# A change to a kernel

A Trainium2 kernel in Tile. Each change is traced through the code before it is run; then its result is given, and at the end why.

## The inputs

From the reference program:

~~~python
kernel_name = 'mk_decoder_postln_d4_seqx_r8_9a095b'
~~~

The reference program's inputs, by name, type and shape:

~~~text
x: float32 [16, 128, 128]
ctx_1024: float32 [16, 128, 128]
mask_BxSxS2_ik1: int32 [16, 128, 128]
mask_BxS2_if1: int32 [16, 128]
L0_attn_W_ih: float32 [80, 128]
L0_attn_W_hh: float32 [80, 20]
L0_attn_b_ih: float32 [80]
L0_attn_b_hh: float32 [80]
L0_attn_W_mu: float32 [3, 20]
L0_attn_b_mu: float32 [3]
L0_attn_W_sig: float32 [1, 20]
L0_attn_b_sig: float32 [1]
L0_xattn_Wq: float32 [128, 128]
L0_xattn_bq: float32 [128]
L0_xattn_Wk: float32 [128, 128]
L0_xattn_bk: float32 [128]
L0_xattn_Wv: float32 [128, 128]
L0_xattn_bv: float32 [128]
L0_xattn_Wo: float32 [128, 128]
L0_xattn_bo: float32 [128]
L0_ffn_g_info: float32 [12, 2, 128]
L0_ffn_W_qkv: float32 [128, 384]
L0_ffn_W_proj: float32 [128, 128]
L0_ffn_b_proj: float32 [128]
L1_attn_Wqkv: float32 [384, 128]
L1_attn_bqkv: float32 [384]
L1_attn_Wout: float32 [128, 128]
L1_attn_bout: float32 [128]
L1_attn_gamma: float32 [128]
L1_attn_beta: float32 [128]
L1_xattn_Wq: float32 [128, 128]
L1_xattn_bq: float32 [128]
L1_xattn_Wk: float32 [128, 128]
L1_xattn_bk: float32 [128]
L1_xattn_Wv: float32 [128, 128]
L1_xattn_bv: float32 [128]
L1_ffn_ln1_g: float32 [128]
L1_ffn_ln1_b: float32 [128]
L1_ffn_w1: float32 [512, 128]
L1_ffn_b1: float32 [512]
L1_ffn_ln2_g: float32 [512]
L1_ffn_ln2_b: float32 [512]
L1_ffn_w2: float32 [128, 512]
L1_ffn_b2: float32 [128]
L2_attn_q_w1: float32 [128, 512]
L2_attn_q_b1: float32 [512]
L2_attn_q_w2: float32 [512, 128]
L2_attn_q_b2: float32 [128]
L2_attn_k_w1: float32 [128, 512]
L2_attn_k_b1: float32 [512]
L2_attn_k_w2: float32 [512, 128]
L2_attn_k_b2: float32 [128]
L2_attn_v_w1: float32 [128, 512]
L2_attn_v_b1: float32 [512]
L2_attn_v_w2: float32 [512, 128]
L2_attn_v_b2: float32 [128]
L2_attn_proj_w: float32 [128, 128]
L2_attn_proj_b: float32 [128]
L2_xattn_Wq: float32 [128, 128]
L2_xattn_bq: float32 [128]
L2_xattn_Wk: float32 [128, 128]
L2_xattn_bk: float32 [128]
L2_xattn_Wv: float32 [128, 128]
L2_xattn_bv: float32 [128]
L2_xattn_Wo: float32 [128, 128]
L2_xattn_bo: float32 [128]
L2_ffn_ln1_g: float32 [128]
L2_ffn_ln1_b: float32 [128]
L2_ffn_w1: float32 [512, 128]
L2_ffn_b1: float32 [512]
L2_ffn_ln2_g: float32 [512]
L2_ffn_ln2_b: float32 [512]
L2_ffn_w2: float32 [128, 512]
L2_ffn_b2: float32 [128]
L3_attn_Wq: float32 [128, 128]
L3_attn_bq: float32 [128]
L3_attn_Wk: float32 [128, 8]
L3_attn_bk: float32 [8]
L3_attn_Wv: float32 [128, 8]
L3_attn_bv: float32 [8]
L3_attn_Wo: float32 [128, 128]
L3_attn_bo: float32 [128]
L3_xattn_ln_m_g: float32 [128]
L3_xattn_ln_m_b: float32 [128]
L3_xattn_ln_l_g: float32 [128]
L3_xattn_ln_l_b: float32 [128]
L3_xattn_Wq: float32 [128, 1024]
L3_xattn_Wkv: float32 [128, 2048]
L3_xattn_Wout: float32 [1024, 128]
L3_ffn_Wg: float32 [8, 128]
L3_ffn_W1: float32 [8, 512, 128]
L3_ffn_b1: float32 [8, 512]
L3_ffn_Wo: float32 [128, 256]
L3_ffn_bo: float32 [128]
~~~

## The kernel

This version passes the check below. Parts that the changes do not touch are left out, as marked.

~~~python
import numpy as _np
import concourse.bass as bass
import concourse.tile as tile
from concourse import mybir
from contextlib import ExitStack
F32 = mybir.dt.float32
F32R = mybir.dt.float32r
BF16 = mybir.dt.bfloat16
I32 = mybir.dt.int32
AF = mybir.ActivationFunctionType
ALU = mybir.AluOpType
AX = mybir.AxisListType
PSUM = bass.MemoryType.PSUM
DRAM = bass.MemoryType.DRAM
B, S, D, H, DK = 16, 128, 128, 16, 8
NG, GB = 4, 4
NT = GB * S
EPS = 1e-5
N2, N3, N4, N8 = 4, 2, 2, 2
NR, NV = 11, 4
RING = {"M": "01", "E": "23"}
SKEW = 3.0
SKEW2 = 6.0
BIG = 1e30
MAGIC = 12582912.0
NH1 = 18
_PERM = _np.array([(2 * hp + j) * DK + d for j in range(2) for d in range(DK) for hp in range(8)])
def _vpad(w):
    return _np.concatenate([w, _np.zeros((w.shape[0], 16), w.dtype)], axis=1)
def _blocks(w):
    k, n = w.shape
    return w.reshape(k // 128, 128, n).transpose(1, 0, 2).reshape(128, -1)
_ROT = _np.array([2, 3, 0, 1])
def layout(i):
    W = {}
# ... lines 36 to 54 left out
    W["l3a"] = _np.concatenate([i["L3_attn_Wq"][:, _PERM], i["L3_attn_Wq"][:, rot],
                                i["L3_attn_Wk"][:, dk], i["L3_attn_Wk"][:, rk],
                                _vpad(_np.tile(i["L3_attn_Wv"], (1, H))), i["L3_attn_Wo"]], 1)
# ... lines 58 to 63 left out
    cols = [("l0x_bq", i["L0_xattn_bq"][_PERM]), ("l0x_bk", i["L0_xattn_bk"][_PERM]),
# ... lines 65 to 71 left out
            ("l3a_bk", i["L3_attn_bk"][dk]), ("l3a_bkr", i["L3_attn_bk"][rk]), ("l3a_bv", _np.tile(i["L3_attn_bv"], H)),
# ... lines 73 to 95 left out
    W = {k: c(v) for k, v in W.items()}
# ... lines 97 to 101 left out
    C = _np.ones((128, S), f)
# ... lines 103 to 117 left out
    K = {"id": _np.eye(128, dtype=f),
# ... lines 119 to 130 left out
    W["k16"] = c(_np.tile(((t + 1) / f(128))[None], (16, 1)).astype(f))
# ... lines 132 to 142 left out
class Decoder:
    def __init__(self, ctx, tc, ap, meta):
        self.ctx, self.tc, self.nc, self.ap, self.meta = ctx, tc, tc.nc, ap, meta
        nc = self.nc
        P = lambda n, bufs=1, **k: ctx.enter_context(tc.tile_pool(name=n, bufs=bufs, **k))
        self.cp = P("const")
        self.xp = P("x", 6)
# ... lines 150 to 152 left out
        self.ps = P("ps", 8, space=PSUM)
        self.rr = 0
        self.set = 0
        self.done = {}
        self.held = {}
        self.ks = {}
        self.nring = {}
        self.nvp = 0
        self.rot = 0
        cp = self.cp
        kt = cp.tile([128, ap["konst"].shape[1]], F32, name="kt")
        nc.sync.dma_start(kt, ap["konst"])
        self.k = {n: kt[:, o:o + w] for n, (o, w) in meta["konst"].items()}
        self.ident = self.k["id"]
        self.identb = cp.tile([128, 128], BF16, name="identb")
        nc.vector.tensor_copy(self.identb, self.ident)
        self.half = cp.tile([128, 16], F32, name="half")
        nc.vector.memset(self.half, -0.5)
        self.onesf = cp.tile([128, 128], F32, name="onesf")
        nc.vector.memset(self.onesf, 1.0)
        self.onesb = cp.tile([1, 128], BF16, name="onesb")
        nc.vector.memset(self.onesb, 1.0)
        self.cols = cp.tile([128, ap["cols"].shape[1]], F32, name="cols")
# ... lines 176 to 178 left out
        dram = lambda n, sh, dt=BF16: self.dp.tile(sh, dt, name=n, bufs=1)
        self.dram = dram
        self.Dq = [dram(f"Dq{n}", [8, 128, NT]) for n in range(NG)]
        self.Dk = [dram(f"Dk{n}", [8, 128, NT]) for n in range(NG)]
        self.Dk7 = [dram(f"Dl{n}", [8, 128, NT]) for n in range(NG)]
        for v, Ds in ((0.0, self.Dq), (1.0, self.Dk + self.Dk7)):
            o = self.T2([128, NT], "fill", BF16)
            nc.vector.memset(o, v)
            for Dt in Ds:
                for s in (6, 7):
                    nc.sync.dma_start(Dt[s], o)
        self.vp = [cp.tile([128, NH1, 32], F32, name=f"vp{n}") for n in range(NV)]
        for n in range(NV):
            nc.gpsimd.memset(self.vp[n], 0.0)
            for h in range(NH1):
                w = 3 if h == 15 else 1
                nc.gpsimd.memset(self.vp[n][:, h, 24 + h % 3:24 + h % 3 + w], 1.0)
    def T2(self, shape, name, dt=F32):
        return self.wk.tile(shape, dt, name=name, tag=f"T2_{self.set}", bufs=N2)
    def T3(self, shape, name, dt=F32):
        return self.wk.tile(shape, dt, name=name, tag=f"T3_{self.set}", bufs=N3)
    def T4(self, shape, name, dt=F32):
        return self.wk.tile(shape, dt, name=name, tag=f"T4_{self.set}", bufs=N4)
    def T8(self, shape, name, dt=F32):
        return self.wk.tile(shape, dt, name=name, tag=f"T8_{self.set}", bufs=N8)
    def S(self, shape, name, dt=F32, bufs=1):
        return self.sm.tile(shape, dt, name=name, tag=f"{name}_{self.set}", bufs=bufs)
    def bank(self, name="bk", dt=F32, which=None):
        h = self.held.get(self.set)
        if which is None:
            which = "o"
            if h:
                self.rot += 1
                which = "o" if self.rot % (len(RING[h]) + 1) == 0 else h
        tag = f"own{self.set}"
        if which != "o":
            r = RING.get(which) or which
            n = self.nring[which] = self.nring.get(which, 0) + 1
            tag = "ring" + r[n % len(r)]
        return self.ps.tile([128, 512 if dt == F32 else 1024], dt, name=name, tag=tag, bufs=1)
    def acquire(self, which="ME"):
        assert self.set not in self.held
        while True:
            for w in which:
                if w not in self.held.values():
                    self.held[self.set] = w
                    return w
            yield 0.5
    def release(self):
        del self.held[self.set]
    def row(self, n):
        if n not in self._rows:
            o, w = self.meta["rows"][n]
            t = self.cp.tile([128, w], F32, name="r_" + n, tag="R1", bufs=NR)
            self.nc.sync.dma_start(t, self.ap["rows"][:, o:o + w].to_broadcast([128, w]))
            self._rows[n] = t
        return self._rows[n]
    def wide_row(self, n):
        o, w = self.meta["rows"][n]
        t = self.T2([128, w], "r_" + n)
        self.nc.sync.dma_start(t, self.ap["rows"][:, o:o + w].to_broadcast([128, w]))
        return t
    def col(self, n, p=128):
        c = self.meta["cols"][n]
        return self.cols[:p, c:c + 1]
    def scaled_col(self, n, s):
        if n not in self.scol:
            t = self.cp.tile([128, 1], F32, name="sc_" + n)
            self.nc.vector.tensor_scalar(t, self.col(n), s, None, ALU.mult)
            self.scol[n] = t
        return self.scol[n]
    def load(self, src, shape, name, T, dt=F32):
        t = T(shape, name, F32 if dt == F32R else dt)
        self.nc.sync.dma_start(t, src)
        return t.bitcast(F32R) if dt == F32R else t
    def wait(self, n):
        while n not in self.done:
            yield 0.25
        return self.done[n]
    def evac(self, out, in_, eng=None):
        if eng is None:
            self.rr += 1
            eng = "sv"[self.rr % 2]
        if eng == "s":
            self.nc.scalar.copy(out, in_)
        else:
            self.nc.vector.tensor_copy(out, in_)
    def pmul(self, out, in_, s):
        self.nc.gpsimd.tensor_scalar(out, in_, s, 0.0, ALU.mult, ALU.add)
    def psub(self, out, a, b):
        self.nc.gpsimd.tensor_tensor(out, a, b, ALU.subtract)
    def padd(self, out, a, b):
        self.nc.gpsimd.tensor_tensor(out, a, b, ALU.add)
    def transpose4(self, x, eng=None, out=None, dt=F32):
        nc = self.nc
        pt = self.bank("ptr", dt)
        for b in range(GB):
            nc.tensor.transpose(pt[:, b * S:(b + 1) * S], x[:, b, :], self.ident if dt == F32 else self.identb)
        if out is None:
            out = self.T2([128, NT], "xT", dt)
        self.evac(out, pt[:, :NT], eng)
        return out
    def bias_x(self, x, row):
        xb = self.xp.tile([128, GB, D], F32, name="xb", tag=f"xb{self.set}", bufs=1)
        r = self.row(row) if isinstance(row, str) else row
        self.padd(xb, x, r.unsqueeze(1).to_broadcast([128, GB, D]))
        return xb
    def stats(self, z, n=GB):
        nc = self.nc
        st = self.S([128, n, 6], "st")
        mv = self.S([128, n, 2], "mv")
        for b in range(n):
            nc.vector.bn_stats(st[:, b, :], z[:, b, :])
        for b in range(n):
            nc.vector.bn_aggr(mv[:, b, :], st[:, b, :])
        rs = self.S([128, n], "rs")
        nm = self.S([128, n], "nm")
        nc.gpsimd.tensor_scalar(rs, mv[:, :, 1], 1.0, EPS, ALU.mult, ALU.add)
        nc.gpsimd.tensor_tensor(rs, rs, self.half[:, :n], ALU.pow)
        nc.gpsimd.tensor_scalar(nm, mv[:, :, 0], -1.0, 0.0, ALU.mult, ALU.add)
        return nm, rs
    def norm(self, out, z, nm, rs, n=GB):
        for b in range(n):
            self.nc.gpsimd.tensor_scalar(out[:, b, :], z[:, b, :], nm[:, b:b + 1], rs[:, b:b + 1], ALU.add, ALU.mult)
    def post_ln(self, z):
        x = self.xp.tile([128, GB, D], F32, name="x", tag=f"x{self.set}", bufs=1)
        self.norm(x, z, *self.stats(z))
        return x
    def resid(self, ps, xb):
        z = self.T2([128, GB, D], "z")
        self.nc.vector.tensor_tensor(z, ps, xb, ALU.add)
        return self.post_ln(z)
    def split3(self, f, ps=None, bias=None, scale=None):
        nc = self.nc
        P3 = self.T3([128, 3, NT], "P3", BF16)
        r = self.T2([128, NT], "r3")
        if f is not None:
            nc.vector.tensor_copy(P3[:, 0, :], f)
            self.psub(r, f, P3[:, 0, :])
        elif bias is not None:
            nc.scalar.activation(P3[:, 0, :], ps, AF.Identity, bias=bias)
            nc.vector.scalar_tensor_tensor(r, ps, bias, P3[:, 0, :], ALU.add, ALU.subtract)
        else:
            nc.scalar.activation(P3[:, 0, :], ps, AF.Copy, scale=scale)
            nc.vector.scalar_tensor_tensor(r, ps, scale, P3[:, 0, :], ALU.mult, ALU.subtract)
        self.pmul(P3[:, 1, :], r, 1.0)
        self.psub(P3[:, 2, :], r, P3[:, 1, :])
        return P3
    def to_dram(self, P3, which, Dt):
        nc = self.nc
        if which == "q":
            for lo, n, o in ((0, 3, 0), (0, 2, 3), (0, 1, 5)):
                nc.sync.dma_start(Dt[o:o + n].rearrange("s p t -> p s t"), P3[:, lo:lo + n, :])
        else:
            for part, n, o in ((0, 3, 0), (1, 2, 3), (2, 1, 5)):
                nc.sync.dma_start(Dt[o:o + n].rearrange("s p t -> p s t"),
                                  P3[:, part:part + 1, :].to_broadcast([128, n, NT]))
    def from_dram(self, Dt):
        st = self.T8([128, 8, NT], "stk", BF16)
        for j in range(2):
            self.nc.sync.dma_start(st[64 * j:64 * j + 64].rearrange("p h t -> p (h t)"),
                                   Dt.rearrange("s (j d hp) t -> j s d (hp t)", j=2, d=DK)[j])
        return st
    def row_max(self, qs, ks, K=48, add=None):
        nc = self.nc
        mx = self.S([128, GB, 2, 8], "mx")
        yield from self.acquire("M")
        for b in range(GB):
            t = slice(b * S, b * S + S)
            for i in range(2):
                pj = [self.bank("psm") for _ in range(2)]
                if add is not None:
                    for ps in pj:
                        nc.tensor.matmul(ps, self.identb, add[b].unsqueeze(1).to_broadcast([128, 4, S]), start=True, stop=True)
                for u in range(4):
                    hp = 4 * i + u
                    for j in range(2):
                        nc.tensor.matmul(pj[j][:, u * S:(u + 1) * S], qs[64 * j:64 * j + 64, hp, t], ks[64 * j:64 * j + 64, hp, t],
                                         start=add is None, stop=True, skip_group_check=True)
                for j in range(2):
                    nc.vector.tensor_reduce(mx[:, b, j, 4 * i:4 * i + 4], pj[j].rearrange("p (h k) -> p h k", h=4), AX.X, ALU.max, negate=True)
            yield 2.5
        self.release()
        mc = self.S([128, GB, 2, 2, 8], "mc", BF16)
        nc.vector.tensor_copy(mc[:, :, :, 0, :], mx)
        nc.vector.tensor_tensor(mc[:, :, :, 1, :], mx, mc[:, :, :, 0, :], ALU.subtract)
        pt = self.bank("ptm", BF16)
        for b in range(GB):
            nc.tensor.transpose(pt[:32, b * S:(b + 1) * S], mc[:, b].rearrange("p j e h -> p (j e h)"), self.identb)
        mt = self.T2([32, NT], "mt", BF16)
        self.evac(mt, pt[:32, :NT])
        Dm = self.dp.tile([32, NT], BF16, name="Dm", tag=f"Dm{self.set}", bufs=1)
        nc.sync.dma_start(Dm, mt)
        for j in range(2):
            nc.sync.dma_start(qs[64 * j + K:64 * j + K + 2].rearrange("p h t -> p (h t)"),
                              Dm.rearrange("(j e h) t -> j e (h t)", j=2, e=2)[j])
        yield 7
    def exp_half(self, b, i, qs, ks, add=None, post=None):
        nc = self.nc
        t = slice(b * S, b * S + S)
        pT = self.T4([128, 8, S], "pT")
        pv = pT.rearrange("p (h j) q -> p h j q", j=2)
        for j in range(2):
            ps = self.bank("pss", which="E")
            if add is not None:
                nc.tensor.matmul(ps, self.identb, add[b].unsqueeze(1).to_broadcast([128, 4, S]), start=True, stop=True)
            for u in range(4):
                hp = 4 * i + u
                nc.tensor.matmul(ps[:, u * S:(u + 1) * S], ks[64 * j:64 * j + 64, hp, t], qs[64 * j:64 * j + 64, hp, t],
                                 start=add is None, stop=True, skip_group_check=True)
            o = pv[:, :, j, :]
            a = ps.rearrange("p (h q) -> p h q", h=4)
            if post is None:
                nc.scalar.activation(o, a, AF.Exp)
            else:
                post(o, a, j)
        return pT
    def v_into(self):
        self.nvp = (self.nvp + 1) % NV
        vp = self.vp[self.nvp]
        return vp, bass.AP(vp.tensor, vp.offset, [vp.ap[0], [96, 6], [40, 3], [1, 8]])
    def v_proj(self, xT, w, bias=None):
        nc = self.nc
        vs = self.T3([128, GB, 144], "vs")
        for b0 in (0, 2):
            pv = self.bank("pv")
            for bb in range(2):
                b = b0 + bb
                nc.tensor.matmul(pv[:, bb * 144:bb * 144 + 144], xT[:, b * S:(b + 1) * S], w, start=True, stop=True)
            o = vs[:, b0:b0 + 2, :]
            a = pv[:, :288].rearrange("p (b c) -> p b c", b=2)
            if bias is None:
                self.evac(o, a)
            else:
                nc.vector.tensor_tensor(o, a, bias.unsqueeze(1).to_broadcast([128, 2, 144]), ALU.add)
        return vs
    def v_copy(self, vs, b):
        vp, o = self.v_into()
        self.pmul(o, vs[:, b, :].rearrange("p (t i d) -> p t i d", i=3, d=8), 1.0)
        return vp
    def weighted(self, i, pT, vp, po, bb):
        nc = self.nc
        for h in ((0, 3, 6, 1, 4, 7, 2, 5), (8, 9, 12, 15, 10, 13, 11, 14))[i]:
            T = 6 * bb + h // 3
            r, c = 32 * (T % 4), T // 4 * S
            nc.tensor.matmul(po[r:r + 32, c:c + S], vp[:, h, :], pT[:, h - 8 * i, :],
                             start=(T < 4 and h % 3 == 0), stop=(h % 3 == 2 or h == 15), skip_group_check=True)
    def normalise(self, oT, at, b0, den_eps=None):
        nc = self.nc
        pq = self.bank("pq")
# ... lines 429 to 431 left out
        rd = self.S([128, 12, 3], "rd")
        if den_eps is not None:
            nc.vector.tensor_scalar(rd, q4[:, :, 24:27], den_eps, None, ALU.add)
            nc.vector.reciprocal(rd, rd)
        else:
            nc.vector.reciprocal(rd, q4[:, :, 24:27])
        nc.vector.tensor_tensor(at[:, b0:b0 + 2, :].rearrange("p b (t i d) -> p (b t) i d", i=3, d=8),
                                q4[:, :, 0:24].rearrange("p t (i d) -> p t i d", d=8),
                                rd.unsqueeze(3).to_broadcast([128, 12, 3, 8]), ALU.mult)
    def out_proj(self, at, n, o, atT=None):
        wo = self.load(self.ap[n][:, o:o + 128], [128, D], "wo", self.T2)
        if atT is None:
            atT = self.transpose4(at[:, :, :128])
        ps = self.bank("pout")
        for b in range(GB):
            self.nc.tensor.matmul(ps[:, b * D:(b + 1) * D], atT[:, b * S:(b + 1) * S], wo, start=True, stop=True)
        return ps.rearrange("p (b d) -> p b d", b=GB)
    def attend(self, qs, ks, vs, add=None, post=None, den_eps=None):
        at = self.T3([128, GB, 144], "at")
        yield from self.acquire("E")
        prev, outs = None, []
        for b in range(GB + 1):
            for i in range(2):
                if b == GB and i == 1:
                    break
                new = None
                if b < GB:
                    if i == 0:
                        vp = self.v_copy(vs, b)
                    new = b, i, self.exp_half(b, i, qs, ks, add, post), vp
                if prev:
                    pb, pi, pT, pvp = prev
                    if pi == 0 and pb % 2 == 0:
                        po = self.bank("po", which="o")
                    self.weighted(pi, pT, pvp, po, pb % 2)
                    if pi == 1 and pb % 2 == 1:
                        oT = self.T2([128, 384], "oT")
                        self.evac(oT, po[:, :384], "s")
                        outs.append(oT)
                prev = new
                yield 1.2
        self.release()
        for n, oT in enumerate(outs):
            self.normalise(oT, at, 2 * n, den_eps)
        return at
    def proj(self, w, xT):
        ps = self.bank("ppr")
        self.nc.tensor.matmul(ps, w, xT, start=True, stop=True)
        return ps
    def fold_bias(self, wo, bv, row):
        nc = self.nc
        pb = self.bank("pb")
        nc.tensor.matmul(pb[:, :D], bv.to_broadcast([128, 128]), wo, start=True, stop=True)
        r = self.cp.tile([128, D], F32, name="fb_" + row)
        o, w = self.meta["rows"][row]
        nc.sync.dma_start(r, self.ap["rows"][:, o:o + w].to_broadcast([128, w]))
        nc.vector.tensor_tensor(r, pb[:, :D], r, ALU.add)
        self.done["bo_" + row[:3]] = r
    def prep_ctx(self, g, layers):
        nc = self.nc
# ... lines 492 to 498 left out
        for li, pre, Ds in ((1, "l0x", self.Dk), (7, "l2x", self.Dk7)):
# ... lines 500 to 513 left out
    def prep(self, layers):
# ... lines 515 to 552 left out
        if 11 in layers:
            for e in range(8):
                yield from self.prep_hl("l3f1", e * 512, 512, f"l3f{e}")
            self.iota8 = self.cp.tile([128, 8], F32, name="iota8")
            for e in range(8):
                nc.vector.memset(self.iota8[:, e:e + 1], 8.0 - e)
            self.hb = self.cp.tile([128, 16], F32, name="hb")
# ... lines 560 to 562 left out
            self.wo3 = self.cp.tile([128, 264], F32, name="wo3")
            nc.sync.dma_start(self.wo3, self.ap["l3fo"])
            self.done["l3f"] = True
        if 9 in layers:
            r8 = DK ** -0.5
            self.cm = self.cp.tile([128, S], BF16, name="cm")
            self.cmT = self.cp.tile([128, S], BF16, name="cmT")
            nc.vector.tensor_scalar(self.cm, self.k["tril"], 1.0, BIG, ALU.subtract, ALU.mult)
            nc.vector.tensor_scalar(self.cmT, self.k["triu"], 1.0, BIG, ALU.subtract, ALU.mult)
            self.cs8 = self.cp.tile([128, 2, S], F32, name="cs8")
# ... lines 573 to 577 left out
    def hilo(self, w, hl):
        nc = self.nc
        nc.scalar.copy(hl[:, 0, :], w)
        self.psub(hl[:, 1, :], w, hl[:, 0, :].bitcast(F32))
    def prep_hl(self, n, o, w, key):
        t = self.load(self.ap[n][:, o:o + w], [128, w], "wst", self.T2)
        hl = self.T4([128, 2, w], "whl", F32R)
        self.hilo(t, hl)
        Dw = self.dram("D" + key, [128, 2, w], F32)
        self.nc.sync.dma_start(Dw, hl.bitcast(F32))
        self.done[key] = Dw
        yield
    def ternary(self, n, dt1, dt2):
        nc = self.nc
        for m, dt in ((0, dt1), (1, dt2)):
# ... lines 593 to 595 left out
            al = self.cp.tile([128, 1], F32, name=f"tqs_{n}{m}")
# ... lines 597 to 611 left out
    def ln_T(self, y, gn, bn, hi, lo):
        nc = self.nc
        pt = self.bank("ptr")
        for b in range(GB):
            nc.tensor.transpose(pt[:, b * S:(b + 1) * S], y[:, b, :], self.ident)
        yT = self.T2([128, NT], "yT")
        nc.scalar.activation(yT, pt, AF.Identity, bias=self.col(bn), scale=self.col(gn))
        nc.vector.tensor_copy(hi, yT)
        self.psub(lo, yT, hi.bitcast(F32))
    def lstm(self, x):
        nc = self.nc
        E = 20
# ... lines 624 to 627 left out
        lp = self.ctx.enter_context(self.tc.tile_pool(name="lstm", bufs=1))
        wih = self.T2([128, 80], "wih")
        nc.sync.dma_start(wih, self.ap["l0a"])
        whh = lp.tile([22, 80], F32, name="whh")
        nc.sync.dma_start(whh, self.ap["hh"])
        wmu = lp.tile([21, 4], F32, name="wmu")
        nc.sync.dma_start(wmu, self.ap["mu"])
        order = (1, 0, 2, 3)
        wx = lp.tile([128, 4, E], F32, name="wx")
        wh = lp.tile([22, 4, E], F32, name="wh")
# ... lines 638 to 644 left out
        h0 = lp.tile([22, B], F32, name="h0")
# ... lines 646 to 648 left out
        U = [lp.tile([E, 5, B], F32, name=f"U{n}") for n in range(2)]
        nc.vector.memset(U[0], 0.0)
        TB = 8
        for t0 in range(0, S, TB):
            with self.tc.high_priority():
# ... lines 654 to 660 left out
                for tt in range(TB):
# ... lines 662 to 667 left out
                    ab = lp.tile([E, 2, B], F32, name="ab", tag="ab", bufs=2)
                    nc.vector.scalar_tensor_tensor(ab, u[:, 0:2, :], 1.0, u[:, 2:4, :], ALU.add, ALU.mult)
                    nc.vector.scalar_tensor_tensor(v[:, 2, :], ab[:, 0, :], 0.5, ab[:, 1, :], ALU.mult, ALU.add)
                    th = lp.tile([E, B], F32, name="th", tag="th", bufs=2)
# ... lines 672 to 681 left out
        sg = lp.tile([128, B], F32, name="sg")
# ... lines 683 to 700 left out
        nmu = lp.tile([128, B], F32, name="nmu")
# ... lines 702 to 704 left out
    def l0_attn(self, x, g):
        nc = self.nc
        nmu, sg = yield from self.wait("lstm")
        yield SKEW * g
        w = self.T2([128, GB, S], "wpos")
# ... lines 710 to 714 left out
        self.nc.gpsimd.affine_select(w, w, [[0, GB], [-1, S]], ALU.is_ge, 0.0, 0, 1)
        sq = self.T2([128, S], "sq")
        for b in range(GB):
            nc.scalar.activation(sq, w[:, b, :], AF.Square, accum_out=ss[:, b:b + 1])
        nc.vector.tensor_scalar(ss, ss, 1e-24, None, ALU.max)
        nc.gpsimd.tensor_tensor(ss, ss, self.half[:, :GB], ALU.pow)
# ... lines 721 to 729 left out
    def mha_x(self, x, g, li, pre, masks=False):
        nc = self.nc
        r8 = DK ** -0.5
        add = addT = None
        if masks:
            add, addT = self.l0_masks(g)
        W = self.load(self.ap[pre][:, :400], [128, 400], "w_" + pre, self.T3)
        self.pmul(W[:, 0:128], W[:, 0:128], r8)
        Dc = yield from self.wait(f"cT{g}")
        cT = self.load(Dc, [128, NT], "cT", self.T2)
        vs = self.v_proj(cT, W[:, 256:400])
        xb = self.bias_x(x, (yield from self.wait("bo_" + pre)))
        xT = self.transpose4(x)
        q3 = self.split3(None, self.proj(W[:, 0:128], xT), self.scaled_col(pre + "_bq", r8))
        self.to_dram(q3, "q", self.Dq[g])
        yield from self.wait(f"k{li}_{g}")
        qs = self.from_dram(self.Dq[g])
        ks = self.ks.pop(g) if li == 1 else self.from_dram(self.Dk7[g])
        yield 20
        yield from self.row_max(qs, ks, add=add)
        at = yield from self.attend(qs, ks, vs, add=addT)
        x = self.resid(self.out_proj(at, pre, 400), xb)
        yield 12
        return x
    def l0_masks(self, g):
        nc = self.nc
        mi = self.load(self.ap["mask_BxSxS2_ik1"][g * GB:(g + 1) * GB].rearrange("b q k -> q b k"), [128, GB, S], "mi", self.T2, I32)
        mm = self.T2([128, 2, NT], "mm", BF16)
        mn, mT = mm[:, 0].rearrange("p (b k) -> p b k", b=GB), mm[:, 1]
        nc.vector.tensor_scalar(mn, mi, 0.0, -1e10, ALU.is_equal, ALU.mult)
        self.transpose4(mn, dt=BF16, out=mT)
        return [mn[:, b, :] for b in range(GB)], [mT[:, b * S:(b + 1) * S] for b in range(GB)]
    def l0_qg(self):
        nc = self.nc
        self.k80 = self.cp.tile([80, 136], F32, name="k80")
        nc.sync.dma_start(self.k80, self.ap["k80"])
        qg = self.cp.tile([128, 2, DK, 8], F32, name="qg")
        o, w = self.meta["rows"]["l0f_qg"]
        nc.sync.dma_start(qg.rearrange("p j d h -> p (j d h)"), self.ap["rows"][:, o:o + w].to_broadcast([128, w]))
        qv = lambda a: a.rearrange("p j d h -> p j h d")
        g2 = self.T2([128, 2, DK, 8], "g2")
# ... lines 771 to 776 left out
        self.sim = self.cp.tile([128, B], F32, name="sim")
        self.nsim = 0
        self.qg = qg
    def l0_sim(self):
# ... lines 781 to 800 left out
        pr = self.cp.tile([128, NG, 4, GB], F32, name="pr")
# ... lines 802 to 810 left out
    def l0_ffn(self, x, g):
        nc = self.nc
        r8 = DK ** -0.5
        if not hasattr(self, "qg"):
            self.l0_qg()
        k80, qg, sim = self.k80, self.qg, self.sim
        yield from self.acquire()
        W = self.load(self.ap["l0f"][:, :400], [128, 400], "w_l0f", self.T3)
        xT = self.transpose4(x)
        ps = self.proj(W[:, 0:128], xT)
        br = self.T2([128, GB, 16, 5], "br")
        for b in range(GB):
            nc.vector.scalar_tensor_tensor(br[:, b], ps[:, b * S:b * S + 5].unsqueeze(1).to_broadcast([128, 16, 5]), r8,
                                           self.k["head"].unsqueeze(2).to_broadcast([128, 16, 5]), ALU.mult, ALU.mult)
        self.to_dram(self.split3(None, ps, scale=r8), "q", self.Dq[g])
        yield 6
# ... lines 827 to 832 left out
        yield 3
        sq = self.T2([128, GB, 2, DK, 8], "sqq")
        nc.scalar.activation(sq.rearrange("p b j d h -> p (b j d h)"), pq, AF.Square)
        dt = self.T2([128, GB, 2, DK, 8], "dtq")
        f3 = lambda a: a.rearrange("p j d h -> p (j d h)")
        nc.vector.tensor_tensor(dt.rearrange("p b j d h -> p b (j d h)"), pq.rearrange("p (b c) -> p b c", b=GB),
                                f3(qg).unsqueeze(1).to_broadcast([128, GB, 128]), ALU.mult)
        n2 = self.S([128, GB, 2, 8], "n2")
        dd = self.S([128, GB, 2, 8], "dd")
        nc.vector.tensor_reduce(n2.rearrange("p b j h -> p (b j) h"), sq.rearrange("p b j d h -> p (b j) h d"), AX.X, ALU.add)
        nc.vector.tensor_reduce(dd.rearrange("p b j h -> p (b j) h"), dt.rearrange("p b j d h -> p (b j) h d"), AX.X, ALU.add)
        rt = self.S([128, GB, 2, 8], "rt")
        nc.scalar.activation(rt, n2, AF.Sqrt)
        nc.vector.reciprocal(rt, rt)
        nc.vector.tensor_tensor(dd, dd, rt, ALU.mult)
        nc.vector.tensor_tensor(n2, n2, rt, ALU.mult)
        nc.vector.tensor_tensor(n2, n2, rt, ALU.mult)
        nc.vector.tensor_scalar(n2, n2, -0.5, 1.5, ALU.mult, ALU.add)
        nc.vector.tensor_tensor(dd, dd, n2, ALU.mult)
        nc.vector.tensor_reduce(sim[:, g * GB:(g + 1) * GB], dd.rearrange("p b j h -> p b (j h)"), AX.X, ALU.add)
        yield 5
        vs = self.v_proj(xT, W[:, 256:400])
        self.release()
        self.nsim += 1
        if self.nsim == NG:
            self.l0_sim()
        pr = yield from self.wait("pr")
        yield SKEW2 * g
        xb = self.bias_x(x, "l0f_bp")
        pt = self.bank("ptp")
        nc.tensor.transpose(pt[:16, :S], pr[:, g].rearrange("p r b -> p (r b)"), self.ident)
        pb = self.S([16, S], "pb", BF16)
        nc.vector.tensor_copy(pb, pt[:16, :S])
        Dp = self.dp.tile([4, NT], BF16, name="Dp", tag=f"Dp{self.set}", bufs=1)
        nc.sync.dma_start(Dp.rearrange("r (b t) -> (r b) t", b=GB), pb)
        qs, ks = self.from_dram(self.Dq[g]), self.from_dram(self.Dk[g])
        for j in range(2):
            nc.sync.dma_start(qs[64 * j + 48:64 * j + 50], Dp[0:2].unsqueeze(1).to_broadcast([2, 8, NT]))
            nc.sync.dma_start(ks[64 * j + 48:64 * j + 50], Dp[2:4].unsqueeze(1).to_broadcast([2, 8, NT]))
        rb = self.T2([1, NT], "rb", BF16)
        nc.sync.dma_start(rb, Dp[3:4])
# ... lines 874 to 879 left out
        mx = self.S([80, GB], "mx5")
# ... lines 881 to 902 left out
        yield from self.row_max(qs, ks, K=50)
        at = yield from self.attend(qs, ks, vs)
        atT = self.transpose4(at[:, :, :128])
        a5 = atT.rearrange("p (b t) -> p b t", b=GB)[:, :, 0:5]
        nc.vector.scalar_tensor_tensor(a5, a5, 0.5, f5.rearrange("p (b q) -> p b q", b=GB)[:, :, 0:5], ALU.mult, ALU.add)
        x = self.resid(self.out_proj(at, "l0f", 400, atT), xb)
        yield 12
        return x
    def l1_attn(self, x, g):
        nc = self.nc
        r8 = DK ** -0.5
        W = self.load(self.ap["l1a"][:, :400], [128, 400], "w_l1a", self.T3)
        xT = self.transpose4(x)
        for n, (o, bn) in enumerate(((0, "l1a_bq"), (128, "l1a_bk"))):
# ... lines 917 to 923 left out
            if n == 0:
                self.pmul(f, f, r8)
            self.to_dram(self.split3(f), "qk"[n], (self.Dq, self.Dk)[n][g])
            yield 6
        vs = self.v_proj(xT, W[:, 256:400], self.row("l1a_bv"))
        yield 10
        qs, ks = self.from_dram(self.Dq[g]), self.from_dram(self.Dk[g])
        xb = self.bias_x(x, "l1a_be")
        tri = self.k["triu"]
        def post(o, p, j):
            if j == 0:
                nc.vector.tensor_tensor(o, p, tri.unsqueeze(1).to_broadcast([128, 4, S]), ALU.mult)
            else:
                nc.scalar.copy(o, p)
                nc.gpsimd.affine_select(o, o, [[0, 4], [1, S]], ALU.is_ge, 0.0, 0, -1)
        at = yield from self.attend(qs, ks, vs, post=post, den_eps=1e-4)
        ps = self.out_proj(at, "l1a", 400)
        z = self.T2([128, GB, D], "z")
        bc = lambda r: self.row(r).unsqueeze(1).to_broadcast([128, GB, D])
        nc.vector.tensor_tensor(z, ps, bc("l1a_bo"), ALU.add)
        self.norm(z, z, *self.stats(z))
        nc.vector.tensor_tensor(z, z, bc("l1a_ga"), ALU.mult)
        nc.vector.tensor_tensor(z, z, xb, ALU.add)
        yield 18
        return self.post_ln(z)
    def l1_xattn(self, x, g):
        nc = self.nc
        W = self.load(self.ap["l1x"], [128, 384], "w_l1x", self.T3)
        Dc = yield from self.wait(f"cT{g}")
        cT = self.load(Dc, [128, NT], "cT", self.T2)
        k = self.T2([128, NT], "k1")
# ... lines 955 to 959 left out
        self.evac(v.rearrange("p b d -> p (b d)"), pv)
        mi = self.load(self.ap["mask_BxS2_if1"][g * GB:(g + 1) * GB].rearrange("b s -> (b s)").unsqueeze(0), [1, NT], "mi1", self.T2, I32)
        mrow = self.T3([1, NT], "mrow", BF16)
        nc.vector.tensor_scalar(mrow, mi, 0.0, -BIG, ALU.is_equal, ALU.mult)
        yield 4
        xT = self.transpose4(x)
        xb = self.bias_x(x, "l1x_bv")
        q = self.T2([128, NT], "q1")
        nc.vector.tensor_scalar(q, self.proj(W[:, 0:128], xT), self.col("l1x_bq"), D ** -0.5, ALU.add, ALU.mult)
        pS = self.bank("ps1")
        nc.tensor.matmul(pS, self.onesb, mrow, start=True, stop=False, skip_group_check=True)
        for b in range(GB):
            t = slice(b * S, b * S + S)
            nc.tensor.matmul(pS[:, t], q[:, t], k[:, t], start=False, stop=True, skip_group_check=True)
        mx = self.S([128, GB], "mx1")
        nc.vector.tensor_reduce(mx, pS.rearrange("p (b k) -> p b k", b=GB), AX.X, ALU.max, negate=True)
        p = self.T2([128, GB, S], "p1")
        s = self.S([128, GB], "s1")
        for b in range(GB):
            nc.scalar.activation(p[:, b, :], pS[:, b * S:(b + 1) * S], AF.Exp, bias=mx[:, b:b + 1], accum_out=s[:, b:b + 1])
        nc.vector.reciprocal(s, s)
        yield 6
# ... lines 982 to 984 left out
        for b in range(GB):
            t = slice(b * S, b * S + S)
            nc.tensor.matmul(po[:, t], pT[:, t], v[:, b, :], start=True, stop=True)
            nc.vector.scalar_tensor_tensor(z[:, b, :], po[:, t], s[:, b:b + 1], xb[:, b, :], ALU.mult, ALU.add)
        x = self.post_ln(z)
        yield 12
        return x
    def l1_ffn(self, x, g):
        nc = self.nc
        D1, a1 = yield from self.wait("l1f0")
        D2, a2 = yield from self.wait("l1f1")
        xb = self.bias_x(x, "l1f_c2")
        y = self.T2([128, GB, D], "y")
        self.norm(y, x, *self.stats(x))
        hi = self.T2([128, NT], "hi", F32R)
        lo = self.T2([128, NT], "lo", F32R)
        self.ln_T(y, "l1f_g1", "l1f_b1", hi, lo)
        t1 = self.load(D1, [128, 512], "t1", self.T2, F32R)
        c1 = self.wide_row("l1f_c1")
        yield 8
        h = self.T8([128, GB, 512], "h")
        yield from self.acquire()
        for b in range(GB):
            t = slice(b * S, b * S + S)
            ph = self.bank("ph")
            nc.tensor.matmul(ph, hi[:, t], t1, start=True, stop=False)
            nc.tensor.matmul(ph, lo[:, t], t1, start=False, stop=True)
            nc.vector.scalar_tensor_tensor(h[:, b, :], ph, a1, c1, ALU.mult, ALU.add)
            nc.scalar.activation(h[:, b, :], h[:, b, :], AF.Gelu)
# ... lines 1014 to 1033 left out
        z = self.T2([128, GB, D], "z")
        nc.vector.scalar_tensor_tensor(z.rearrange("p b d -> p (b d)"), po, a2, xb.rearrange("p b d -> p (b d)"), ALU.mult, ALU.add)
        x = self.post_ln(z)
        yield 12
        return x
    def mm3(self, ps, wh, wl, xh, xl, first=True, last=True):
        nc = self.nc
        nc.tensor.matmul(ps, wh, xh, start=first, stop=False)
        nc.tensor.matmul(ps, wh, xl, start=False, stop=False)
        nc.tensor.matmul(ps, wl, xh, start=False, stop=last)
    def xT_hilo(self, x):
        nc = self.nc
        pt = self.bank("ptr")
        for b in range(GB):
            nc.tensor.transpose(pt[:, b * S:(b + 1) * S], x[:, b, :], self.ident)
        hi = self.T2([128, NT], "hi", F32R)
        lo = self.T2([128, NT], "lo", F32R)
        nc.scalar.copy(hi, pt)
        nc.vector.tensor_tensor(lo, pt, hi.bitcast(F32), ALU.subtract)
        return hi, lo
    def l2_attn(self, x, g):
        nc = self.nc
        r8 = DK ** -0.5
        xb = self.bias_x(x, (yield from self.wait("bo_l2a")))
        xh, xl = self.xT_hilo(x)
        vs = None
        lk = yield from self.acquire()
        for n, nm in enumerate("qkv"):
            Dw = yield from self.wait(f"l2a{n}")
            w1 = self.load(Dw, [128, 2, 512], "w2a", self.T4, F32R)
            o, w = ((0, 512), (512, 512), (1024, 576))[n]
            w2 = self.load(self.ap["l2a2"][:, o:o + w], [128, w], "w2b", self.T3)
            if nm == "q":
                self.pmul(w2, w2, r8)
            h = self.T8([128, 4, NT], "hm")
            for k in range(4):
                ph = self.bank("ph", which=lk)
                self.mm3(ph, w1[:, 0, k * 128:k * 128 + 128], w1[:, 1, k * 128:k * 128 + 128], xh, xl)
                nc.scalar.activation(h[:, k, :], ph, AF.Gelu, bias=self.col(f"l2a_{nm}1{k}"))
                if k % 2:
                    yield 3
            if nm == "v":
                vs = self.T3([128, GB, 144], "vs")
                for b0 in (0, 2):
                    pv = self.bank("pv2")
                    for bb in range(2):
                        b = b0 + bb
                        for k in range(4):
                            nc.tensor.matmul(pv[:, bb * 144:bb * 144 + 144], h[:, k, b * S:(b + 1) * S], w2[:, k * 144:k * 144 + 144], start=k == 0, stop=k == 3)
                    self.evac(vs[:, b0:b0 + 2, :].rearrange("p b c -> p (b c)"), pv[:, :288])
                    yield 2
            else:
                pp = self.bank("pp", which="o")
                for k in range(4):
                    nc.tensor.matmul(pp, w2[:, k * 128:k * 128 + 128], h[:, k, :], start=k == 0, stop=k == 3)
                bias = self.scaled_col("l2a_q2", r8) if nm == "q" else self.col("l2a_k2")
                self.to_dram(self.split3(None, pp, bias), nm, (self.Dq, self.Dk)[n][g])
                yield 4
        self.release()
        qs, ks = self.from_dram(self.Dq[g]), self.from_dram(self.Dk[g])
        yield 10
        yield from self.row_max(qs, ks)
        at = yield from self.attend(qs, ks, vs)
        x = self.resid(self.out_proj(at, "l2a2", 1600), xb)
        yield 12
        return x
# ... lines 1100 to 1107 left out
        for b in range(n):
            nc.gpsimd.tensor_scalar(y[:, b, :], y[:, b, :], r[:, b:b + 1], MAGIC, ALU.mult, ALU.add)
        nc.vector.tensor_scalar(q, y, MAGIC, 127.0, ALU.subtract, ALU.min)
        nc.vector.tensor_scalar(q, q, -128.0, None, ALU.max)
        return q, m
    def l2_ffn(self, x, g):
        nc = self.nc
        D1, a1 = yield from self.wait("l2f0")
        D2, a2 = yield from self.wait("l2f1")
        xb = self.bias_x(x, "l2f_c2")
        y = self.T2([128, GB, D], "y")
        self.norm(y, x, *self.stats(x))
        bc = lambda n: self.row(n).unsqueeze(1).to_broadcast([128, GB, D])
        nc.vector.tensor_tensor(y, y, bc("l2f_g1"), ALU.mult)
        nc.vector.tensor_tensor(y, y, bc("l2f_b1"), ALU.add)
        q, m = self.quant(y, GB, D, self.T2)
        t1 = self.load(D1, [128, 512], "t1", self.T2, BF16)
        c1 = self.wide_row("l2f_c1")
        yield 12
        qT = self.transpose4(q, dt=BF16)
        s1 = self.S([128, GB], "s8")
        nc.vector.tensor_scalar(s1, m, a1, None, ALU.mult)
# ... lines 1130 to 1140 left out
        g2, b2 = self.wide_row("l2f_g2"), self.wide_row("l2f_b2")
        nc.vector.tensor_tensor(h, h, g2.unsqueeze(1).to_broadcast([128, GB, 512]), ALU.mult)
        nc.vector.tensor_tensor(h, h, b2.unsqueeze(1).to_broadcast([128, GB, 512]), ALU.add)
        yield 3
        q, m = self.quant(h, GB, 512, self.T4)
# ... lines 1146 to 1155 left out
        for b in range(GB):
            for k in range(4):
                nc.tensor.matmul(po[:, b * D:(b + 1) * D], qT[:, k, b * S:(b + 1) * S], t2[:, 128 * k:128 * k + 128],
                                 start=k == 0, stop=k == 3)
            nc.vector.scalar_tensor_tensor(z[:, b, :], po[:, b * D:(b + 1) * D], m[:, b:b + 1], xb[:, b, :], ALU.mult, ALU.add)
        x = self.post_ln(z)
        yield 12
        return x
    def l3_attn(self, x, g):
        nc = self.nc
        yield from self.wait("l3a")
        W = self.load(self.ap["l3a"][:, :656], [128, 656], "w_l3a", self.T3)
        xb = self.bias_x(x, (yield from self.wait("bo_l3a")))
        xT = self.transpose4(x)
        cs = lambda a: a.unsqueeze(1).to_broadcast([128, GB, S])
        v4 = lambda a: a.rearrange("p (b t) -> p b t", b=GB)
        for n, (o, b0, b1, c, s) in enumerate(((0, "l3a_bq", "l3a_bqr", self.cs8[:, 0, :], self.cs8[:, 1, :]),
                                               (256, "l3a_bk", "l3a_bkr", self.k["cos"], self.k["sin"]))):
            p0, p1 = self.proj(W[:, o:o + 128], xT), self.proj(W[:, o + 128:o + 256], xT)
            f = self.T2([128, NT], "f")
            e = self.T2([128, NT], "e1")
            nc.vector.scalar_tensor_tensor(v4(f), v4(p0), self.col(b0), cs(c), ALU.add, ALU.mult)
            nc.vector.scalar_tensor_tensor(v4(e), v4(p1), self.col(b1), cs(s), ALU.add, ALU.mult)
            self.padd(f, f, e)
            self.to_dram(self.split3(f), "qk"[n], (self.Dq, self.Dk)[n][g])
            yield 6
        vs = self.v_proj(xT, W[:, 512:656])
        qs, ks = self.from_dram(self.Dq[g]), self.from_dram(self.Dk[g])
        yield 12
        yield from self.row_max(qs, ks, add=[self.cm] * GB)
        at = yield from self.attend(qs, ks, vs, add=[self.cmT] * GB)
        x = self.resid(self.out_proj(at, "l3a", 656), xb)
        yield 12
        return x
    def l3_xattn(self, x, g):
        nc = self.nc
        Dh = yield from self.wait(f"ch{g}")
        khl = self.T8([128, 2, GB, 2, S], "khl", F32R)
        for e in range(2):
# ... lines 1195 to 1206 left out
        yield 10
        Dm = yield from self.wait("mh")
        z = self.T2([128, GB, D], "z")
        for ho in range(2):
            oT = self.T8([128, 4, NT], "oT3")
            for hq in range(2):
                n = 2 * ho + hq
                Dv = yield from self.wait(f"l3v{n}")
                wv = self.load(Dv, [128, 2, 256], "wv3", self.T3, F32R)
                for b0 in (0, 2):
# ... lines 1217 to 1280 left out
    def l3_ffn(self, x, g):
        nc = self.nc
        yield from self.wait("l3f")
        wo = self.wo3
        pt = self.bank("ptr")
# ... lines 1286 to 1297 left out
        gt, at = self.T3([128, 384], "gt"), [0]
        def T(n, s=sh):
            w = s[1] * (s[2] if len(s) == 3 else 1)
            a = gt[:, at[0]:at[0] + w]
            at[0] += w
            return a.rearrange("p (b e) -> p b e", b=GB) if len(s) == 3 else a
# ... lines 1304 to 1343 left out
        bo = self.row("l3f_bo")
# ... lines 1345 to 1347 left out
        for e in range(8):
            Dw = yield from self.wait(f"l3f{e}")
            w1 = self.load(Dw, [128, 2, 512], "w3f", self.T4, F32R)
            gs = self.T8([128, 2, NT], "g3")
# ... lines 1352 to 1369 left out
    def group(self, g, x, layers, out):
        fs = {0: self.l0_attn, 2: self.l0_ffn, 3: self.l1_attn, 4: self.l1_xattn, 5: self.l1_ffn, 6: self.l2_attn,
              8: self.l2_ffn, 9: self.l3_attn, 10: self.l3_xattn, 11: self.l3_ffn}
        yield from self.wait("prep")
        if 1 in layers:
            self.ks[g] = self.from_dram(self.Dk[g])
# ... lines 1376 to 1386 left out
def build(tc, ap, out, meta, layers=range(12)):
    nc = tc.nc
    with ExitStack() as ctx:
# ... lines 1390 to 1392 left out
        for g in range(NG):
            d.set = g
            x = d.xp.tile([128, GB, D], F32, name="x", tag=f"x{g}", bufs=1)
# ... lines 1396 to 1414 left out
_DIRECT = ("x", "ctx_1024", "mask_BxSxS2_ik1", "mask_BxS2_if1")
def kernel(**inputs):
# ... lines 1417 to 1423 left out
    ap = {n: nc.dram_tensor("in_" + n, a.shape, mybir.dt.from_np(a.dtype), kind="ExternalInput").ap() for n, a in arrays.items()}
    out = nc.dram_tensor("out_0", (B, S, D), F32, kind="ExternalOutput").ap()
# ... lines 1426 to 1430 left out
~~~

## The check

Each version is built for the chip and then run in the instruction-level simulator with its race detector on. The run must end, and the outputs must be finite and agree with the reference within bounds. A version can fail by a data race, a semaphore race, a deadlock, NaN or inf, wrong values, a read of memory that it has not written, or a refusal by the build. The simulator fills memory that was never written with NaN and refuses most reads of bytes that still belong to an earlier tile. Tile gives a tile its slot at its first write; tiles of one tag take their slots in the order in which the code first writes them, while other ready work may be reordered; a deadlock over slots is found when the kernel is built.

## Change 1, to the kernel above

~~~diff
--- before.py
+++ after.py
@@ -17,7 +17,7 @@
 NT = GB * S
 EPS = 1e-5
 N2, N3, N4, N8 = 4, 2, 2, 2
-NR, NV = 11, 4
+NR, NV, NZ = 11, 3, 3
 RING = {"M": "01", "E": "23"}
 SKEW = 3.0
 SKEW2 = 6.0
@@ -187,6 +187,11 @@
             for Dt in Ds:
                 for s in (6, 7):
                     nc.sync.dma_start(Dt[s], o)
+        self.kz = [cp.tile([128, 8, 2, S], BF16, name=f"kz{n}") for n in range(NZ)]
+        self.nkz = 0
+        for kz in self.kz:
+            for j in range(2):
+                nc.vector.memset(kz[64 * j:64 * j + 64, :, 1 - j, :], 0.0)
         self.vp = [cp.tile([128, NH1, 32], F32, name=f"vp{n}") for n in range(NV)]
         for n in range(NV):
             nc.gpsimd.memset(self.vp[n], 0.0)
@@ -279,10 +284,9 @@
         self.evac(out, pt[:, :NT], eng)
         return out
     def bias_x(self, x, row):
-        xb = self.xp.tile([128, GB, D], F32, name="xb", tag=f"xb{self.set}", bufs=1)
         r = self.row(row) if isinstance(row, str) else row
-        self.padd(xb, x, r.unsqueeze(1).to_broadcast([128, GB, D]))
-        return xb
+        self.padd(x, x, r.unsqueeze(1).to_broadcast([128, GB, D]))
+        return x
     def stats(self, z, n=GB):
         nc = self.nc
         st = self.S([128, n, 6], "st")
@@ -373,18 +377,26 @@
             nc.sync.dma_start(qs[64 * j + K:64 * j + K + 2].rearrange("p h t -> p (h t)"),
                               Dm.rearrange("(j e h) t -> j e (h t)", j=2, e=2)[j])
         yield 7
-    def exp_half(self, b, i, qs, ks, add=None, post=None):
+    def spread(self, ks, b):
+        self.nkz = (self.nkz + 1) % NZ
+        kz = self.kz[self.nkz]
+        for j in range(2):
+            r = slice(64 * j, 64 * j + 64)
+            self.pmul(kz[r, :, j, :], ks[r, :, b * S:b * S + S], 1.0)
+        return kz
+    def exp_half(self, b, i, qs, ks, kz, add=None, post=None):
         nc = self.nc
         t = slice(b * S, b * S + S)
         pT = self.T4([128, 8, S], "pT")
         pv = pT.rearrange("p (h j) q -> p h j q", j=2)
         for j in range(2):
             ps = self.bank("pss", which="E")
+            r = slice(0, 128) if kz is not None else slice(64 * j, 64 * j + 64)
             if add is not None:
                 nc.tensor.matmul(ps, self.identb, add[b].unsqueeze(1).to_broadcast([128, 4, S]), start=True, stop=True)
             for u in range(4):
                 hp = 4 * i + u
-                nc.tensor.matmul(ps[:, u * S:(u + 1) * S], ks[64 * j:64 * j + 64, hp, t], qs[64 * j:64 * j + 64, hp, t],
+                nc.tensor.matmul(ps[:, u * S:(u + 1) * S], ks[r, hp, t] if kz is None else kz[:, hp, j, :], qs[r, hp, t],
                                  start=add is None, stop=True, skip_group_check=True)
             o = pv[:, :, j, :]
             a = ps.rearrange("p (h q) -> p h q", h=4)
@@ -446,7 +458,7 @@
         for b in range(GB):
             self.nc.tensor.matmul(ps[:, b * D:(b + 1) * D], atT[:, b * S:(b + 1) * S], wo, start=True, stop=True)
         return ps.rearrange("p (b d) -> p b d", b=GB)
-    def attend(self, qs, ks, vs, add=None, post=None, den_eps=None):
+    def attend(self, qs, ks, vs, add=None, post=None, den_eps=None, zeros=True):
         at = self.T3([128, GB, 144], "at")
         yield from self.acquire("E")
         prev, outs = None, []
@@ -458,7 +470,8 @@
                 if b < GB:
                     if i == 0:
                         vp = self.v_copy(vs, b)
-                    new = b, i, self.exp_half(b, i, qs, ks, add, post), vp
+                        kz = self.spread(ks, b) if zeros and add is None else None
+                    new = b, i, self.exp_half(b, i, qs, ks, kz, add, post), vp
                 if prev:
                     pb, pi, pT, pvp = prev
                     if pi == 0 and pb % 2 == 0:
@@ -738,8 +751,9 @@
         Dc = yield from self.wait(f"cT{g}")
         cT = self.load(Dc, [128, NT], "cT", self.T2)
         vs = self.v_proj(cT, W[:, 256:400])
-        xb = self.bias_x(x, (yield from self.wait("bo_" + pre)))
+        bo = yield from self.wait("bo_" + pre)
         xT = self.transpose4(x)
+        xb = self.bias_x(x, bo)
         q3 = self.split3(None, self.proj(W[:, 0:128], xT), self.scaled_col(pre + "_bq", r8))
         self.to_dram(q3, "q", self.Dq[g])
         yield from self.wait(f"k{li}_{g}")
@@ -841,7 +855,7 @@
         dd = self.S([128, GB, 2, 8], "dd")
         nc.vector.tensor_reduce(n2.rearrange("p b j h -> p (b j) h"), sq.rearrange("p b j d h -> p (b j) h d"), AX.X, ALU.add)
         nc.vector.tensor_reduce(dd.rearrange("p b j h -> p (b j) h"), dt.rearrange("p b j d h -> p (b j) h d"), AX.X, ALU.add)
-        rt = self.S([128, GB, 2, 8], "rt")
+        rt = self.S([128, GB, 2, 8], "mx")
         nc.scalar.activation(rt, n2, AF.Sqrt)
         nc.vector.reciprocal(rt, rt)
         nc.vector.tensor_tensor(dd, dd, rt, ALU.mult)
@@ -936,7 +950,7 @@
             else:
                 nc.scalar.copy(o, p)
                 nc.gpsimd.affine_select(o, o, [[0, 4], [1, S]], ALU.is_ge, 0.0, 0, -1)
-        at = yield from self.attend(qs, ks, vs, post=post, den_eps=1e-4)
+        at = yield from self.attend(qs, ks, vs, post=post, den_eps=1e-4, zeros=False)
         ps = self.out_proj(at, "l1a", 400)
         z = self.T2([128, GB, D], "z")
         bc = lambda r: self.row(r).unsqueeze(1).to_broadcast([128, GB, D])
@@ -993,9 +1007,9 @@
         nc = self.nc
         D1, a1 = yield from self.wait("l1f0")
         D2, a2 = yield from self.wait("l1f1")
-        xb = self.bias_x(x, "l1f_c2")
         y = self.T2([128, GB, D], "y")
         self.norm(y, x, *self.stats(x))
+        xb = self.bias_x(x, "l1f_c2")
         hi = self.T2([128, NT], "hi", F32R)
         lo = self.T2([128, NT], "lo", F32R)
         self.ln_T(y, "l1f_g1", "l1f_b1", hi, lo)
@@ -1054,8 +1068,9 @@
     def l2_attn(self, x, g):
         nc = self.nc
         r8 = DK ** -0.5
-        xb = self.bias_x(x, (yield from self.wait("bo_l2a")))
+        bo = yield from self.wait("bo_l2a")
         xh, xl = self.xT_hilo(x)
+        xb = self.bias_x(x, bo)
         vs = None
         lk = yield from self.acquire()
         for n, nm in enumerate("qkv"):
@@ -1114,9 +1129,9 @@
         nc = self.nc
         D1, a1 = yield from self.wait("l2f0")
         D2, a2 = yield from self.wait("l2f1")
-        xb = self.bias_x(x, "l2f_c2")
         y = self.T2([128, GB, D], "y")
         self.norm(y, x, *self.stats(x))
+        xb = self.bias_x(x, "l2f_c2")
         bc = lambda n: self.row(n).unsqueeze(1).to_broadcast([128, GB, D])
         nc.vector.tensor_tensor(y, y, bc("l2f_g1"), ALU.mult)
         nc.vector.tensor_tensor(y, y, bc("l2f_b1"), ALU.add)
@@ -1165,8 +1180,9 @@
         nc = self.nc
         yield from self.wait("l3a")
         W = self.load(self.ap["l3a"][:, :656], [128, 656], "w_l3a", self.T3)
-        xb = self.bias_x(x, (yield from self.wait("bo_l3a")))
+        bo = yield from self.wait("bo_l3a")
         xT = self.transpose4(x)
+        xb = self.bias_x(x, bo)
         cs = lambda a: a.unsqueeze(1).to_broadcast([128, GB, S])
         v4 = lambda a: a.rearrange("p (b t) -> p b t", b=GB)
         for n, (o, b0, b1, c, s) in enumerate(((0, "l3a_bq", "l3a_bqr", self.cs8[:, 0, :], self.cs8[:, 1, :]),
~~~

### Trace

1. The diff, hunk by hunk.
- Constants: NV 4 to 3 (value tiles `vp`), new NZ = 3.
- `__init__`: three persistent tiles `kz{n}` [128, 8, 2, S] BF16, with half of each zeroed.
- `bias_x`: no `xb` tile or tag; the sum is written into `x`.
- `spread`: new, copies one batch of `ks` into a `kz`. `exp_half` takes `kz` and reads 128 rows when it is given.
- `attend`: new flag `zeros`, calls `spread` at i == 0.
- `mha_x`, `l2_attn`, `l3_attn`: `bias_x` moves after the transpose. `l1_ffn`, `l2_ffn`: it moves after `norm`.
- `l0_ffn`: `rt` takes tag `mx_{set}`.
- `l1_attn`: `zeros=False`.

2. NV = 3. `v_into` steps `nvp` modulo 3. In `attend`, b=0 copies to vp[1]; b=1, i=0 copies to vp[2] and then issues `weighted(1, ...)` with vp[1]; b=2 copies to vp[0] and issues the last use of vp[2]; b=3 copies to vp[1], whose last reader was issued in trip b=1. Could another group advance `nvp` in between? `acquire("E")` yields until "E" is in no `held` value, and `release` comes after the last `weighted`, so one `attend` runs at a time. The three tiles are persistent, and a copy onto an old one is a tracked write after read. The one-columns at 24 + h % 3 lie outside the offsets that the copy writes: three heads span 96 elements, with value starts 0, 40 and 80, each 8 wide. Nothing overwrites the ones.

3. `kz` initialisation. `kz[64 * j:64 * j + 64, :, 1 - j, :]` zeroes rows 0-63 of plane 1 and rows 64-127 of plane 0. `spread` writes rows 0-63 of plane 0 (j=0) and rows 64-127 of plane 1 (j=1). The four blocks cover the whole tile, and no `spread` touches a zeroed block. The read `kz[:, hp, j, :]` takes 128 rows: rows 64j to 64j+63 hold the key, the others zero. Every byte has a writer before the first read. The copy is `tensor_scalar` on GpSimd, SBUF to SBUF, input and output at the same partitions starting at 0 or 64. BF16 times 1.0 plus 0.0 is exact back in BF16.

4. Does the 128-row contraction add anything? The product adds zero times the other half of `qs`, so that half must be finite. `from_dram` fills rows 64j..64j+63 for both j. Planes 0 to 5 come from `to_dram` (3 + 2 + 1), and planes 6 and 7 from the fill with 0.0. `row_max` then writes rows 64j+48 and 64j+49 in both halves, or 50 and 51 with K=50, where `l0_ffn` puts `Dp` in 48 and 49. All are finite: no mask of 1e30 enters `qs`, since masks go through `add`, with which `kz` is None, or, in `l0_ffn`, into `ks`. The sum is therefore the former 64-row one.

5. Do later writes to `ks` miss the copy? `l0_ffn` writes `ks[64 * j + 48:...]` from `Dp[2:4]` before `row_max` and `attend`, so `spread` copies those rows too. `row_max` writes only `qs`. All 64 rows and the 8 heads of batch b are taken by `ks[r, :, b * S:b * S + S]`, matching `t` in `exp_half`.

6. `kz` rotation. b=0 uses kz[1] in (0,0) and (0,1); `kz` stays bound across i=1. b=1 takes kz[2], b=2 kz[0], and b=3 kz[1], whose readers were issued three spreads earlier. The next group's attend starts at kz[2]. The E lock from step 2 keeps another group from rotating between i=0 and i=1. Each write after the matmuls' read is an ordinary tracked dependency.

7. PSUM. The four matmuls of `ps` write disjoint 128-column slices of one bank with start True and never accumulate, so clearing the bits loses nothing. The operands now span all row groups. The Trainium skill's PSUM page warns of two different row tiles writing one bank. With `kz`, every write in this call uses the one full-height tile, and j=0 and j=1 take the two banks of ring "23" in turn. A bank's next user is a new tile behind the Exp reader. The operands are both BF16, with 128 stationary columns and 128 moving columns. The path with `add` or `zeros=False` keeps `ks[r, hp, t]` at 64 rows, as before.

8. In-place `bias_x`. The question is who reads the raw `x` afterwards. `mha_x`: `transpose4(x)` comes first, then only `xb`. `l2_attn`: `xT_hilo(x)` first. `l3_attn`: transpose first. `l1_ffn` and `l2_ffn`: `norm(y, x, *self.stats(x))` evaluates the statistics and the normalisation first; later lines use `y` and `xb`. `l1_attn` and `l1_xattn`: `transpose4(x)` precedes `bias_x`, and the printed lines after use `xb`. `l0_ffn`: `xT` is made early, `sim` uses `pq`, and the printed lines after `bias_x` use `xb`. Lines 874 to 902 and the start of `l3_xattn` are left out, so their use of `x` cannot be checked. The PE and VectorE reads before the GpSimd write are on the same tile, so Tile orders them. The element-wise add reads and writes the same address per element.

9. Could the `x{set}` tag with bufs=1 deadlock? The old `x` is now live until the residual. `resid` reads `xb` into `z`, and only then does `post_ln` take statistics of `z` and make the first write of the new `x`. In `l1_xattn` the four `scalar_tensor_tensor` instructions precede `post_ln`; in `l1_ffn` and `l2_ffn` the same holds; in `l1_attn` `tensor_tensor(z, z, xb)` precedes it. The slot is freed by instructions that never need the new tile, so there is no cycle.

10. Moved waits. `bo = yield from self.wait(...)` keeps the yield in its former place; only the add moves. The T2 tiles keep their order, since `xb` never was one. `row()` is called slightly later in `l1_ffn` and `l2_ffn`. The row names printed are l0f_bp, l1a_bv, l1a_be, l1a_bo, l1a_ga, l1x_bv, l1f_c2, l2f_c2, l2f_g1, l2f_b1 and l3f_bo: 11, equal to NR. No slot is recycled by the reordering.

11. `rt` under tag `mx`. Shape [128, 4, 2, 8] F32 is the same 256 bytes as `mx` in `row_max`. The earlier `mx` of `mha_x` was last read building `mc`. `rt` is last read in `n2 * rt`, before the `l0_ffn` `row_max` writes its `mx`. `mx5` and `mx1` have their own tags. The lifetimes do not overlap.

12. Space per partition. Added: 3 × 8 × 2 × 128 × 2 = 12288 bytes. Removed: `xb` 4 × 2048 = 8192, one `vp` 18 × 32 × 4 = 2304, `rt` 4 × 256 = 1024, in all 11520. Net growth is 768 bytes. The total cannot be formed because pool tiles are in left-out lines.

13. Weighing. No printed access fails. The riskiest new access is the 128-row read of `kz` with `qs`; it is closed by the memset of plane 1 - j together with the full fill of `qs` in `from_dram`. The second is the in-place `x`, closed by the moved `bias_x` lines. What remains is the 768 bytes of growth and the unprinted users of `x`. The forecast is a pass.

Verdict before the run: it passes the check (chance of passing: 85 in 100).

### Result

The version passed the check.

## Why change 1 passed

A near version deadlocked:

~~~text
DeadlockException: Deadlock detected!
Tile pv_4778 (needed by I-4779, InstMatmult from kernel.py::419) is waiting for a slot of tag 'ring0' of pool 'ps' (bufs=1); all of that tag's slots are held by pqt_4709.
Tile pv_4828 (needed by I-4829, InstMatmult from kernel.py::419) is waiting for a slot of tag 'own1' of pool 'ps' (bufs=1); all of that tag's slots are held by pqt_4768.
Tile dtq_4741 (needed by I-4742, InstTensorTensor from kernel.py::852) is waiting for a slot of tag 'T2_3' of pool 'work' (bufs=4); all of that tag's slots are held by br_4551, kf_4696, sqq_4739, xT_4547.
[cut]
~~~

From that version to this one:

~~~diff
--- before.py
+++ after.py
@@ -856,5 +856,5 @@
         nc.vector.tensor_reduce(n2.rearrange("p b j h -> p (b j) h"), sq.rearrange("p b j d h -> p (b j) h d"), AX.X, ALU.add)
         nc.vector.tensor_reduce(dd.rearrange("p b j h -> p (b j) h"), dt.rearrange("p b j d h -> p (b j) h d"), AX.X, ALU.add)
-        rt = sq[:, 0, :, :, :].rearrange("p j d h -> p (j d h)")[:, :64].rearrange("p (b j h) -> p b j h", b=GB, j=2)
+        rt = self.S([128, GB, 2, 8], "mx")
         nc.scalar.activation(rt, n2, AF.Sqrt)
         nc.vector.reciprocal(rt, rt)
~~~

The tight place is tag `T2_{set}` with N2 = 4 in `l0_ffn`. The near run shows `dtq_4741` waiting on `T2_3`, whose four slots are held by `br_4551`, `kf_4696`, `sqq_4739` and `xT_4547`.

In that version `rt` is a view of `sq`, so `sq` stays live until the last read of `rt`. One of those reads is `nc.vector.tensor_tensor(dd, dd, rt, ALU.mult)`. `dd` comes from reducing `dt`, and `dt` needs the slot `sq` holds: a cycle. The other holders give no way out. `xT` waits for `v_proj`, whose `pv_4778` waits for `ring0`, held by `pqt_4709`; `dt` reads `pq`, the likely owner of that bank. The last readers of `br` and `kf` are in left-out lines, and the message shows both still held.

Here `rt = self.S([128, GB, 2, 8], "mx")` lives in the small pool. The last reader of `sq` is then the reduction into `n2`, which needs nothing of `dt`, so the slot frees. In the kernel before the change the own tag `"rt"` gave the same protection.

Two rules decide. A tile's release depends on all its accessors, so a view that is still read keeps the slot. The check's text adds that a deadlock over slots is found at build. Sharing `mx` is safe because `rt` is last read before `row_max` writes its own `mx`.

The trace in hindsight. The forecast was right. Step 11 comes nearest: it clears the `mx` tag by lifetimes and by 256 bytes per tile, but never asks what `rt` could do to the slots of `T2_{set}`, where the near version broke. Steps 3 and 4 close the 128-row read, and step 9 closes the slot question of the in-place `x`. Step 12's net 768 bytes recounts correctly; its open total is settled by the build. Step 8 left lines 874 to 902 and the start of `l3_xattn` open. Its list is too short: lines 1014 to 1033 of `l1_ffn`, lines 1130 to 1155 of `l2_ffn` (all but a few) and much of `l3_ffn` are left out too, so its "later lines use `y` and `xb`" holds only for the printed ones. The pass settles those uses of `x` for the simulator only. A run on a chip: not run.

To carry over. When a small scratch tile is moved into another tile's storage, check whether the host tile's longer life spans the first write of a later tile of the same tag that the scratch's readers depend on. Here four `T2` slots left room only if `sq` ended at its reduction.
